# A change to a kernel

A Trainium2 kernel in raw Bass. Each change is traced through the code before it is run; then its result is given, and at the end why.

## The inputs

The reference program's inputs, by name, type and shape:

~~~text
x: float32 [6250, 256]
src: int32 [106250]
dst: int32 [106250]
L0_gnn_W_gcn: float32 [256, 64]
L0_gnn_b_gcn: float32 [64]
L0_gnn_W_out: float32 [64, 256]
L0_gnn_b_out: float32 [256]
L0_mix_w_qkv: float32 [256, 768]
L0_mix_b_qkv: float32 [768]
L0_mix_kln_g: float32 [32]
L0_mix_kln_b: float32 [32]
L0_mix_vln_g: float32 [32]
L0_mix_vln_b: float32 [32]
L0_mix_w1: float32 [256, 256]
L0_mix_b1: float32 [256]
L0_mix_w2: float32 [256, 256]
L0_mix_b2: float32 [256]
L0_ffn_Wr: float32 [256, 8]
L0_ffn_br: float32 [8]
L0_ffn_W1: float32 [8, 256, 256]
L0_ffn_b1: float32 [8, 256]
L0_ffn_g1: float32 [8, 256]
L0_ffn_be1: float32 [8, 256]
L0_ffn_m1: float32 [8, 256]
L0_ffn_v1: float32 [8, 256]
L0_ffn_W2: float32 [8, 256, 256]
L0_ffn_b2: float32 [8, 256]
L0_ffn_g2: float32 [8, 256]
L0_ffn_be2: float32 [8, 256]
L0_ffn_m2: float32 [8, 256]
L0_ffn_v2: float32 [8, 256]
L0_ffn_Wo: float32 [8, 256, 256]
L0_ffn_bo: float32 [8, 256]
L1_gnn_W: float32 [256, 256]
L1_gnn_att_src: float32 [8, 32]
L1_gnn_att_dst: float32 [8, 32]
L1_gnn_bias: float32 [256]
L1_mix_w_qkv: float32 [256, 1536]
L1_mix_w_out: float32 [512, 256]
L1_mix_b_out: float32 [256]
L1_ffn_W_gat: float32 [256, 16]
L1_ffn_att_src: float32 [4, 4]
L1_ffn_att_dst: float32 [4, 4]
L1_ffn_b_gat: float32 [16]
L1_ffn_ln_gamma: float32 [16]
L1_ffn_ln_beta: float32 [16]
L1_ffn_W1: float32 [4, 256, 512]
L1_ffn_b1: float32 [4, 512]
L1_ffn_W2: float32 [4, 512, 256]
L1_ffn_b2: float32 [4, 256]
L1_ffn_edge_index: int32 [2, 131072]
~~~

## The kernel

This version passes the check below. Parts that the changes do not touch are left out, as marked.

~~~python
import math
from contextlib import ExitStack
import concourse.bass as bass
from concourse import mybir
F32 = mybir.dt.float32
BF16 = mybir.dt.bfloat16
I32 = mybir.dt.int32
U32 = mybir.dt.uint32
ALU = mybir.AluOpType
ACT = mybir.ActivationFunctionType
AXX = mybir.AxisListType.X
ENG = mybir.EngineType
# ... lines 13 to 18 left out
TPI = 7
ITER = W // TPI
# ... lines 21 to 104 left out
class Norm:
# ... lines 106 to 120 left out
    def statistics(self, v, i):
        for j in range(TPI):
            self.tile_statistics(v, i, j)
        self.aggregate(v, i)
    def tile_statistics(self, v, i, j):
        v.bn_stats(self.stats[:, j], xtile(self.R, TPI * i + j)).then_inc(self.s_stat, 1)
    def aggregate(self, v, i):
        v.wait_ge(self.s_stat, TPI * i + TPI)
        v.sem_inc(self.s_seen, 1)
        for j in range(TPI):
            v.bn_aggr(self.mv[:, j], self.stats[:, j]).then_inc(self.s_mv, 1)
        v.wait_ge(self.s_mv, TPI * i + TPI)
        v.tensor_scalar(self.var[:, :], self.mv[:, :, 1], LN_EPS, None, ALU.add).then_inc(self.s_var, 1)
    def normalise(self, v, i):
        R = self.R
        v.wait_ge(self.s_std, i + 1)
        v.reciprocal(self.rstd[:, :], self.std[:, :]).then_inc(self.s_rstd, 1)
        v.wait_ge(self.s_rstd, i + 1)
        v.wait_ge(self.s_tp, TPI * i)
        for j in range(TPI):
            v.tensor_scalar(self.xn[:, j], xtile(R, TPI * i + j), self.mv[:, j, 0:1], self.rstd[:, j:j + 1],
                            ALU.subtract, ALU.mult).then_inc(self.s_xn, 1)
# ... lines 143 to 193 left out
class Prelude:
# ... lines 195 to 207 left out
    def store(cls, R, lo, n):
        return R.XT[:, :, :].rearrange("p c n -> p (c n)")[:, lo:lo + n]
    @classmethod
    def weights(cls, R):
        return cls.store(R, 0, C * cls.KV).rearrange("p (c n) -> p c n", c=C)
# ... lines 213 to 216 left out
        at = C * self.KV
# ... lines 218 to 277 left out
    def sync(self, s):
# ... lines 279 to 284 left out
        for n in range(W):
# ... lines 286 to 296 left out
            elif 0 <= k - len(loads) < TPI:
# ... lines 298 to 313 left out
    def tensor(self, t):
        R = self.R
        def edges(q):
            b = q % self.ROWS
            t.wait_ge(self.s_hot, q + 1)
            t.wait_ge(self.s_rows[b], 16 * GROUP * (q // self.ROWS + 1))
            if q >= 2:
                t.wait_ge(self.s_acc, GROUP * (q - 1))
            for u in range(GROUP):
                for k in range(PARTS):
                    mm = t.matmul(self.pe[:, q % 2, u * GCOL:(u + 1) * GCOL], self.hot[:, q % self.HOTS, :, u],
                                  self.rows[:, b, u, k * GCOL:(k + 1) * GCOL], start=(k == 0), stop=(k == PARTS - 1))
            mm.then_inc(self.s_sum, 1)
# ... lines 327 to 344 left out
        for n in range(W + self.LAG):
# ... lines 346 to 349 left out
            for q in self.share(n) if n < W else ():
                edges(q)
        for q in self.late(0):
            edges(q)
# ... lines 354 to 358 left out
        for q in self.late(1):
            edges(q)
# ... lines 361 to 370 left out
        for q in self.late(2):
            edges(q)
# ... lines 373 to 382 left out
        for q in self.late(3):
            edges(q)
    def scalar(self, a):
# ... lines 386 to 407 left out
        for n in range(W + 1):
# ... lines 409 to 412 left out
            if n < W:
                a.activation(R.X[:, n, :], R.X[:, n, :], ACT.Identity, bias=R.less[:, n:n + 1],
                             scale=R.more[:, n:n + 1]).then_inc(self.s_node, 1)
    def vector(self, v):
# ... lines 417 to 427 left out
        def add_edges(q):
            aws = placed(v, columns_of(acc, self.windows(ENG.DVE, q)))
            one_hot(q + self.HOTS - 1)
            v.wait_ge(self.s_sum, q + 1)
            for u, aw in enumerate(aws):
                if GROUP * q + u:
                    v.wait_ge(self.s_acc, GROUP * q + u)
                v.tensor_tensor(aw, aw, self.pe[:, q % 2, u * GCOL:(u + 1) * GCOL], ALU.add).then_inc(self.s_acc, 1)
# ... lines 436 to 478 left out
        for n in range(W + 1):
# ... lines 480 to 483 left out
            for q in self.share(n) if n < W else ():
                add_edges(q)
# ... lines 486 to 492 left out
        for q in self.late(0):
            add_edges(q)
# ... lines 495 to 509 left out
        for q in self.late(1):
            add_edges(q)
# ... lines 512 to 517 left out
        for q in self.late(2):
            add_edges(q)
# ... lines 520 to 523 left out
        for q in self.late(3):
            add_edges(q)
class Front:
# ... lines 527 to 545 left out
        at = C * Prelude.KV
# ... lines 547 to 726 left out
    def scalar(self, a):
# ... lines 728 to 745 left out
        def normalise(i, j):
            if i >= ITER:
                return
            n = TPI * i + j
            a.wait_ge(nm.s_rstd, i + 1)
            if i:
                a.wait_ge(nm.s_tp, n - TPI + 1)
            a.activation(nm.xn[:, j], R.X[:, n, :], ACT.Identity, bias=R.less[:, n:n + 1],
                         scale=nm.rstd[:, j:j + 1]).then_inc(nm.s_xn, 1)
# ... lines 755 to 777 left out
        for j in range(TPI):
            normalise(0, j)
        for n in range(W):
# ... lines 781 to 790 left out
            if j >= 2:
                normalise(i + 1, j - 2)
            if j == TPI - 1:
                normalise(i + 1, j - 1)
                normalise(i + 1, j)
# ... lines 796 to 802 left out
    def vector(self, v):
# ... lines 804 to 820 left out
        def rates(i):
# ... lines 822 to 824 left out
            st.then(v.tensor_scalar(R.more[:, TPI * i:TPI * (i + 1)], nm.rstd[:, :], 1.0, None, ALU.add))
# ... lines 826 to 1005 left out
class RouterSort:
# ... lines 1007 to 1027 left out
    def span(cls, u):
        if u < cls.UNIT1:
            lo = cls.PIECE * (u - 1)
            return max(lo, 0), max(min(lo + cls.PIECE, cls.FIRST), 0)
        k, part = divmod(u - cls.UNIT1, 3)
        lo = cls.FIRST + sum(cls.FREE + n for n in range(1, k + 1))
        if part == 0:
            return lo, lo + k + 1
        lo += k + 1 + (part - 1) * (cls.FREE // 2)
        return lo, lo + cls.FREE // 2
    @classmethod
    def turns(cls, u):
        return u is not None and cls.UNIT1 <= u < cls.COUNT0 and (u - cls.UNIT1) % 3 < 2
    @classmethod
    def rounds(cls, u):
        return sum(cls.turns(k) for k in range(u))
    @classmethod
    def where(cls, s, u):
        return (s + cls.rounds(u + 1)) % 2
# ... lines 1047 to 1060 left out
        for b in range(4):
            k = 4 * half + b
            mm = t.transpose(bank[:, b * P:(b + 1) * P], src[:, k * P:(k + 1) * P], self.R.ident[:, :])
        return mm
    def tensor_total(self, t, bank):
        t.wait_ge(self.s_cnt, W)
        return t.matmul(bank[:, 0:W], self.R.ones[:, :], self.cnt[:, :], start=True, stop=True)
    def turned(self, u, half):
        return self.key[self.where(self.span(u)[0], u)][:, half * FB // 2:(half + 1) * FB // 2]
    def compare(self, v, st, s, u):
        k, b = self.SUB[s]
        d = 1 << (b if b < self.FREE else b - self.FREE)
        src = self.key[self.where(s, u)][:, :].rearrange("p (n two d) -> p n two d", two=2, d=d)
        dst = self.key[self.where(s + 1, u)][:, :].rearrange("p (n two d) -> p n two d", two=2, d=d)
        v.tensor_tensor(dst[:, :, 0, :], src[:, :, 0, :], src[:, :, 1, :], ALU.min).then_inc(self.s_step, 1)
        st.n += 1
        st.then(v.tensor_tensor(dst[:, :, 1, :], src[:, :, 0, :], src[:, :, 1, :], ALU.max))
    def flip(self, v, st, k, tile):
        if k < self.FREE - 1:
            x = tile[:, :].rearrange("p (n q d) -> p n (q d)", q=4, d=1 << k)[:, :, 1 << k:3 << k]
            st.then(v.tensor_scalar(x, x, -1.0, None, ALU.mult))
        elif k == self.FREE - 1:
            for half in range(2):
                x = tile[:, half * FB // 2:(half + 1) * FB // 2]
                c = 8 if half else 0
                st.then(v.tensor_scalar(x, x, self.sign[:, c:c + 1], None, ALU.mult))
        else:
            c = k - self.FREE + 1
            st.then(v.tensor_scalar(tile[:, :], tile[:, :], self.sign[:, c:c + 1], None, ALU.mult))
    def build(self, v, st):
        v.wait_ge(self.s_part, 1)
        st.then(v.tensor_scalar(self.gray[:, 0:1], self.part[:, :], 1, None, ALU.arith_shift_right))
        st.then(v.tensor_tensor(self.gray[:, 1:2], self.gray[:, 0:1], self.part[:, :], ALU.bitwise_xor))
        st.then(v.tensor_scalar(self.bits[:, 0:1], self.part[:, :], 1, None, ALU.bitwise_and))
        for c in range(1, 8):
            st.then(v.tensor_scalar(self.bits[:, c:c + 1], self.gray[:, 1:2], c - 1, 1, ALU.arith_shift_right,
                                    ALU.bitwise_and))
        st.then(v.tensor_scalar(self.sign[:, 0:8], self.bits[:, :], -2.0, 1.0, ALU.mult, ALU.add))
        st.then(v.tensor_scalar(self.sign[:, 8:9], self.sign[:, 0:1], -1.0, None, ALU.mult))
        v.wait_ge(self.s_rec, 32)
        key = self.key[0][:, :].bitcast(I32)
        high = self.key[1][:, :].bitcast(I32)
        st.then(v.tensor_scalar(high, high, SPAN - 1, KEY0 >> SBITS, ALU.min, ALU.add))
        st.then(v.tensor_scalar(high, high, SBITS, None, ALU.logical_shift_left))
        st.then(v.tensor_scalar(key, key, SPAN - 1, None, ALU.min))
        st.then(v.tensor_tensor(key, key, high, ALU.bitwise_or))
        x = self.key[0][:, :].rearrange("p (n two d) -> p n two d", two=2, d=2)[:, :, 1, :]
        st.then(v.tensor_scalar(x, x, -1.0, None, ALU.mult))
    def quarter(self, u, part, lo, hi):
        at, of = (max(part - 2, 0), 2) if self.turns(u) else (part, 4)
        if self.turns(u) and part < 2:
            return range(0)
        return range(lo + (hi - lo) * at // of, lo + (hi - lo) * (at + 1) // of)
    def vector(self, v, st, u, part):
        if u == 0 and part == 2:
            self.build(v, st)
        elif 0 < u < self.COUNT0:
            if self.turns(u) and part == 2:
                v.wait_ge(self.s_back, 2 * self.rounds(u + 1))
            for s in self.quarter(u, part, *self.span(u)):
                self.compare(v, st, s, u)
                k, b = self.SUB[s]
                if b == 0 and k < self.LOG:
                    self.flip(v, st, k, self.key[self.where(s + 1, u)])
        elif self.COUNT0 <= u < self.TOTAL:
            lo = 1 + self.COUNTS * (u - self.COUNT0)
            for w in self.quarter(u, part, lo, lo + self.COUNTS):
                last = self.key[self.where(len(self.SUB), u)]
                v.wait_ge(self.s_cnt, w - 1)
                v.tensor_scalar(self.key[self.where(len(self.SUB) + 1, u)][:, :], last[:, :], self.bound(w), None,
                                ALU.is_lt, ALU.add, accum_out=self.cnt[:, w:w + 1]).then_inc(self.s_cnt, 1)
        elif u == self.TOTAL and part == 2:
            v.memset(self.cnt[:, 0:1], 0.0).then_inc(self.s_cnt, 1)
        if u < self.COUNT0 and part == 3:
            v.sem_inc(self.s_piece, 1)
    @staticmethod
    def bound(w):
        return math.ldexp(1.0 + (w * P << SBITS) / (1 << 23) % 1.0, (KEY0 >> 23) + (w * P << SBITS >> 23) - 127)
class Stage1:
    ROWS = 5
# ... lines 1141 to 1146 stand in the diff
        return GSLOTS // GROUP if k == W else -(-(-(-k * (GB + W - 2) // (W - 1))) // GROUP)
    @classmethod
    def first(cls):
        return cls.total(0)
    @classmethod
    def need(cls, n):
# ... lines 1153 to 1159 stand in the diff
                lo = mark + (cls.need(n) - mark) * (u - at) // (end - at)
                return lo, mark + (cls.need(n) - mark) * (u + 1 - at) // (end - at)
            mark, at = cls.need(n), end
        return mark, mark
    @classmethod
    def share(cls, u, k):
        lo, hi = cls.groups(u)
        return range(lo + (hi - lo) * k // 4, lo + (hi - lo) * (k + 1) // 4)
    @staticmethod
    def sorting(c, e):
        if c == ITER - 1:
            return 5 * (ITER - 1) + e
        return 5 * c + e - 1 if 1 <= e <= 5 else None
    def uses(self):
        def coming(n, what, count):
            return [(what, n, k) for k in range(count)]
        PAIRS = self.PAIRS
        out = coming(0, "mix", 4) + coming(0, "ht", 2) + coming(0, "y", PAIRS) + coming(0, "xt", PAIRS)
        out += coming(0, "lg", 1)
        for c in range(ITER):
            more = c + 1 < ITER
            for e in range(E0):
                su = self.sorting(c, e)
                turn = RouterSort.turns(su)
                out += [("sort", su, 0)] * turn
                if e == 7 and more:
                    out += coming(c + 1, "y", PAIRS)
                out += [("sort", su, 1)] * turn
                out += [("gt", c, 0), ("gt", c, 1)] * (e == 0)
                out += [("mix", c + 1, e)] * (e < 4 and more)
                if e == 6 and more:
                    out += coming(c + 1, "ht", 2)
                out += [("bo", c, e - 1)] * (1 <= e <= PAIRS)
                out += [("sum", 0, 0)] * (su == RouterSort.TOTAL + 1)
                if e == 7 and more:
                    out += coming(c + 1, "xt", PAIRS) + coming(c + 1, "lg", 1)
        return out
    def __init__(self, f, nc, R, A):
        self.nc, self.R, self.A = nc, R, A
        self.GROUPS = self.need(ITER - 1)
        self.acc = R.gacc
        PAIRS = self.PAIRS
        store = R.XT[:, :, :].rearrange("p c n -> p (c n)")
        size = E0 * C * D
        def weights(k):
            return store[:, k * size:(k + 1) * size].rearrange("p (e c d) -> p e c d", e=E0, c=C)
        self.w1, self.w2, self.wo = (weights(k) for k in range(3))
        self.wa = store[:, 3 * size:3 * size + GH * GC]
        self.s_att, self.s_att_used = f.sem("att"), f.sem("attused")
        self.mw2 = R.ahead.mw2
        self.wout = R.ahead.wout
        self.b2 = R.ahead.b2
        self.bg = R.ahead.bg
        self.wr = R.ahead.wr
        self.br = R.ahead.br
        self.bo, self.bop = R.ahead.bo, R.ahead.bop
        self.gs = f.sb("gs", [P, TPI, PARTS * 32])
        self.gb = f.sb("gb", [P, TPI, E0], BF16)
        self.bn = R.ahead.bn
        self.scale = f.sb("scale", [P, 2, E0 * C])
        self.shift = f.sb("shift", [P, 2, E0 * C])
        self.rows = f.sb("rows", [P, self.ROWS, GROUP, GPAD], BF16)
        self.hot = f.sb("hot", [P, self.HOTS, P, GROUP], BF16)
        self.count = f.sb("count", [P, P, GROUP], BF16)
        self.xm = R.ahead.xm
        self.hid = f.sb("hid", [P, C, TOK])
        self.hf = f.sb("hf", [P, TPI, GCOL])
        self.nd = f.sb("nd", [P, TPI])
        self.ht = f.sb("ht", [GCOL, TPI, P])
        self.stats = f.sb("stats", [P, TPI, 6])
        self.mv = f.sb("mv", [P, TPI, 2])
        self.var = f.sb("var", [P, TPI])
        self.std = f.sb("std", [P, TPI])
        self.rstd = f.sb("rstd", [P, TPI])
        self.xn = f.sb("xn", [P, TPI, D])
        self.xt = f.sb("xt", [P, C, TOK])
        self.lg = f.sb("lg", [P, TPI, E0])
        self.mx = f.sb("mx", [P, TPI])
        self.gate = f.sb("gate", [P, 2, TPI, E0])
        self.gt = f.sb("gt", [PARTS * 32, TPI, P], BF16)
# ... lines 1240 to 1261 left out
        self.at = {u: k for k, u in enumerate(self.uses())}
        self.free, acts = [], 0
        for what, n, k in self.uses():
            if what == "y":
                self.free.append((self.s_x, 2 * TPI * n + min(2 * k + 2, TPI)))
            elif what == "bo":
                self.free.append((self.s_x, 2 * TPI * n + TPI + min(2 * k + 2, TPI)))
            elif what == "lg":
                self.free.append((self.s_lr, n + 1))
            elif what == "sum":
# ... lines 1272 to 1333 left out
    def tensor(self, t):
# ... lines 1335 to 1344 left out
        def edges(q):
            b = q % self.ROWS
            t.wait_ge(self.s_hot, q + 1)
            t.wait_ge(self.s_rows[b], 16 * GROUP * (q // self.ROWS + 1))
            if q >= 2:
                t.wait_ge(self.s_acc, GROUP * (q - 1))
            for u in range(GROUP):
                for k in range(PARTS):
                    mm = t.matmul(self.pe[:, q % 2, u * GCOL:(u + 1) * GCOL], self.hot[:, q % self.HOTS, :, u],
                                  self.rows[:, b, u, k * GCOL:(k + 1) * GCOL], start=(k == 0), stop=(k == PARTS - 1))
            mm.then_inc(self.s_sum, 1)
# ... lines 1356 to 1371 left out
                mm = t.transpose(self.bank("ht", n, k)[0:GCOL, (j - 4 * k) * P:(j - 4 * k + 1) * P], self.hf[:, j, :],
                                 R.ident[:, :])
            mm.then_inc(self.s_side, 1)
        def rest(n, k):
            take("y", n, k)
            if k == 0:
                t.wait_ge(self.s_sa, self.free[self.at["ht", n, 1]][1])
            for j in self.pair(k):
                o = self.bank("y", n, k)[:, (j - 2 * k) * D:(j - 2 * k + 1) * D]
                for c in range(C):
                    t.matmul(o, self.hid[:, c, j * P:(j + 1) * P], self.mw2[:, c, :], start=(c == 0), stop=False)
                mm = t.matmul(o, self.ht[:, j, :], self.wout[:, :], start=False, stop=True)
            mm.then_inc(self.s_side, 1)
        def turn_rows(n, k):
            take("xt", n, k)
            t.wait_ge(self.s_xn, TPI * n + self.pair(k)[-1] + 1)
            for j in self.pair(k):
                for c in range(C):
                    o = (2 * (j - 2 * k) + c) * P
                    mm = t.transpose(self.bank("xt", n, k)[:, o:o + P], self.xn[:, j, c * P:(c + 1) * P], R.ident[:, :])
            mm.then_inc(self.s_side, 1)
        def logits(n):
            take("lg", n, 0)
            t.wait_ge(self.s_sa, self.free[self.at["xt", n, self.PAIRS - 1]][1])
            for j in range(TPI):
                for c in range(C):
                    mm = t.matmul(self.side[:, j * E0:(j + 1) * E0], self.xt[:, c, j * P:(j + 1) * P], self.wr[:, c, :],
                                  start=(c == 0), stop=(c == C - 1))
            mm.then_inc(self.s_side, 1)
        def turn_gates(n, k):
            take("gt", n, k)
            t.wait_ge(self.s_gate, n + 1)
            for j in range(4 * k, min(4 * k + 4, TPI)):
                mm = t.transpose(self.side[0:PARTS * 32, (j - 4 * k) * P:(j - 4 * k + 1) * P], self.gs[:, j, :],
                                 R.ident[:, :])
            mm.then_inc(self.s_side, 1)
        def gated_bias(n, k):
            take("bo", n, k)
            if k == 0:
                t.wait_ge(self.s_sa, self.free[self.at["gt", n, 1]][1])
            for j in self.pair(k):
                mm = t.matmul(self.side[:, (j - 2 * k) * D:(j - 2 * k + 1) * D], self.gt[:, j, :], self.bop[:, :],
                              start=True, stop=True)
            mm.then_inc(self.s_side, 1)
        def sorting(u, half):
            take("sort", u, half)
            self.sort.tensor_turn(t, u, half, self.side).then_inc(self.s_side, 1)
        def layer(c, e, l, k):
            h, fb = divmod(k, 2)
            unit = E0 * c + e
            m = 4 * (2 * unit + l) + k
            if c == 0 and l == 0 and k == 0:
                t.wait_ge(self.s_w[e], 48)
            if m >= 3:
                t.wait_ge(self.s_g, m - 2)
            if l and fb == 0:
                t.wait_ge(self.s_g, 8 * unit + 2 * h + 2)
            if e == 0 and l == 0 and fb == 0:
                t.wait_ge(self.s_sa, self.free[self.at["xt", c, (1, self.PAIRS - 1)[h]]][1])
            src = self.h1 if l else self.xt
            for i in range(C):
                mm = t.matmul(self.ph[:, m % 3, 0:HALF], (self.w1, self.w2)[l][:, e, i, fb * P:(fb + 1) * P],
                              src[:, i, h * HALF:(h + 1) * HALF], start=(i == 0), stop=(i == C - 1))
            mm.then_inc(self.s_h, 1)
        def last(c, e, k):
            unit = E0 * c + e
            q = self.PAIRS * unit + k
            if k < 2:
                t.wait_ge(self.s_g, 8 * unit + 6 + 2 * k)
            if q >= 2:
                t.wait_ge(self.s_a, TPI * ((q - 1) // self.PAIRS) + 2 * ((q - 1) % self.PAIRS))
            for j in self.pair(k):
                for i in range(C):
                    mm = t.matmul(self.po[:, q % 2, j - 2 * k, :], self.h2[:, i, j * P:(j + 1) * P],
                                  self.wo[:, e, i, :], start=(i == 0), stop=(i == C - 1))
            mm.then_inc(self.s_o, 1)
        t.wait_ge(self.s_made, 1)
        for q in range(4):
            mix(0, q)
        for k in range(2):
# ... lines 1452 to 1462 stand in the diff
                unit = E0 * c + e
                su = self.sorting(c, e)
                for q in self.share(unit, 0):
                    edges(q)
                for k in range(4):
                    if e == 7 and more:
                        rest(c + 1, k)
                    layer(c, e, 1, k)
                    if k == 2 and self.sort.turns(su):
                        sorting(su, 0)
                for q in self.share(unit, 1):
                    edges(q)
                if self.sort.turns(su):
                    sorting(su, 1)
                if e == 0:
                    turn_gates(c, 0)
                if e + 1 < E0:
                    for k in range(4):
                        layer(c, e + 1, 0, k)
                for q in self.share(unit, 2):
                    edges(q)
                if e == 0:
                    turn_gates(c, 1)
                for k in range(self.PAIRS):
                    if k == 2:
                        for q in self.share(unit, 3):
                            edges(q)
                        if 1 <= e <= self.PAIRS:
                            gated_bias(c, e - 1)
                        if su == self.sort.TOTAL + 1:
                            take("sum", 0, 0)
                            self.sort.tensor_total(t, self.side).then_inc(self.s_side, 1)
                    last(c, e, k)
                    if k == 0 and e < 4 and more:
                        mix(c + 1, e)
                    if k < 2 and e == 6 and more:
                        turn_sums(c + 1, k)
                    if k and e == 7 and more:
                        turn_rows(c + 1, k - 1)
                if e == 7 and more:
                    layer(c + 1, 0, 0, 0)
                    turn_rows(c + 1, self.PAIRS - 1)
                    layer(c + 1, 0, 0, 1)
                    logits(c + 1)
                    layer(c + 1, 0, 0, 2)
                    layer(c + 1, 0, 0, 3)
    def scalar(self, a):
        def arrived(what, n, k):
            a.wait_ge(self.s_side, self.at[what, n, k] + 1)
        def mixed(n, q):
            arrived("mix", n, q)
            fb, h = divmod(q, 2)
            a.activation(self.hid[:, fb, h * HALF:(h + 1) * HALF], self.bank("mix", n, q)[:, 0:HALF], ACT.Gelu,
                         bias=self.R.beff[:, fb:fb + 1]).then_inc(self.s_sa, 1)
        def degree_root(n):
            a.wait_ge(self.s_nd, n + 1)
            a.activation(self.nd[:, :], self.nd[:, :], ACT.Sqrt).then_inc(self.s_ndr, 1)
        def sums_turned(n, k):
            arrived("ht", n, k)
            m = min(4, TPI - 4 * k)
            a.activation(self.ht[:, 4 * k:4 * k + m, :],
                         self.bank("ht", n, k)[0:GCOL, 0:m * P].rearrange("p (j t) -> p j t", j=m), ACT.Copy)\
                .then_inc(self.s_sa, 1)
        def spread_root(n):
            a.wait_ge(self.s_var, n + 1)
            a.activation(self.std[:, :], self.var[:, :], ACT.Sqrt).then_inc(self.s_std, 1)
        def rows_turned(n, k):
            arrived("xt", n, k)
            m = len(self.pair(k))
            a.activation(self.xt[:, :, 2 * k * P:(2 * k + m) * P].rearrange("p c (j t) -> p j c t", j=m),
                         self.bank("xt", n, k)[:, 0:m * C * P].rearrange("p (j c t) -> p j c t", j=m, c=C), ACT.Copy)\
                .then_inc(self.s_sa, 1)
        def gates_exp(n):
            a.wait_ge(self.s_lg, n + 1)
            a.activation(self.lg[:, :, :], self.lg[:, :, :], ACT.Exp).then_inc(self.s_ex, 1)
        def gates_turned(n, k):
            arrived("gt", n, k)
            m = min(4, TPI - 4 * k)
            a.activation(self.gt[:, 4 * k:4 * k + m, :],
                         self.side[0:PARTS * 32, 0:m * P].rearrange("p (j t) -> p j t", j=m), ACT.Copy).then_inc(self.s_sa, 1)
# ... lines 1543 to 1571 left out
        for c in range(ITER):
            more = c + 1 < ITER
            for e in range(E0):
# ... lines 1575 to 1585 left out
                if e == 6 and more:
# ... lines 1587 to 1592 left out
                if e < 4 and more:
                    mixed(c + 1, e)
                if e == 6 and more:
                    for k in range(2):
                        sums_turned(c + 1, k)
                if e == 7 and more:
# ... lines 1599 to 1603 left out
    def vector(self, v):
# ... lines 1605 to 1621 left out
        def add_edges(qs):
            for q in qs:
                t = GROUP * (self.first() + q)
                _, ws = self.nc.values_load_multi_w_load_instructions(
                    R.gwin[0:1, t:t + GROUP], engines=(ENG.DVE,), min_val=0, max_val=W - 1,
                    skip_runtime_bounds_check_because="a count of at most W - 1 windows")
                aws = placed(v, columns_of(self.acc, ws))
                one_hot(q + self.HOTS - 1)
                v.wait_ge(self.s_sum, q + 1)
                for u, aw in enumerate(aws):
                    if GROUP * q + u:
                        v.wait_ge(self.s_acc, GROUP * q + u)
                    v.tensor_tensor(aw, aw, self.pe[:, q % 2, u * GCOL:(u + 1) * GCOL], ALU.add).then_inc(self.s_acc, 1)
# ... lines 1635 to 1664 left out
        def aggregate(n):
            v.wait_ge(self.s_bs, TPI * (n + 1))
            for j in range(TPI):
                v.bn_aggr(self.mv[:, j], self.stats[:, j]).then_inc(self.s_mv, 1)
            v.wait_ge(self.s_mv, TPI * (n + 1))
            v.tensor_scalar(self.var[:, :], self.mv[:, :, 1], LN_EPS, None, ALU.add).then_inc(self.s_var, 1)
        def deviation(n):
            v.wait_ge(self.s_std, n + 1)
            st.then(v.reciprocal(self.rstd[:, :], self.std[:, :]))
            if n:
                v.wait_ge(self.s_side, self.at["xt", n - 1, self.PAIRS - 1] + 1)
        def normalise(n, k):
            for j in self.pair(k):
                v.tensor_scalar(self.xn[:, j], x(n, j), self.mv[:, j, 0:1], self.rstd[:, j:j + 1], ALU.subtract,
                                ALU.mult).then_inc(self.s_xn, 1)
# ... lines 1680 to 1690 left out
            st.then(v.tensor_reduce(self.mx[:, :], self.lg[:, :, :], AXX, ALU.add))
            st.then(v.reciprocal(self.mx[:, :], self.mx[:, :]))
            st.then(v.tensor_tensor(self.gate[:, n % 2], self.lg[:, :, :], wide, ALU.mult))
            if n:
                v.wait_ge(self.s_side, self.at["gt", n - 1, 1] + 1)
            g4 = self.gs[:, :, :].rearrange("p j (k e) -> p j k e", e=32)
            def every(x):
                return x.unsqueeze(2).to_broadcast([P, TPI, PARTS, E0])
            st.then(v.tensor_copy(self.gb[:, :, :], self.gate[:, n % 2]))
            st.then(v.tensor_copy(g4[:, :, :, 0:E0], every(self.gb[:, :, :])))
            st.then(v.tensor_tensor(self.lg[:, :, :], self.gate[:, n % 2], self.gb[:, :, :], ALU.subtract))
            st.then(v.tensor_copy(self.gb[:, :, :], self.lg[:, :, :]))
            st.then(v.tensor_copy(g4[:, :, :, E0:2 * E0], every(self.gb[:, :, :])))
            st.then(v.tensor_tensor(self.lg[:, :, :], self.lg[:, :, :], self.gb[:, :, :], ALU.subtract))
            st.then(v.tensor_copy(g4[:, :, :, 2 * E0:3 * E0], every(self.lg[:, :, :])))
            v.sem_inc(self.s_gate, 1)
        def add_bias(n, k):
            arrived("bo", n, k)
            before = E0 * n + k + (k < 2)
            for j in self.pair(k):
                v.wait_ge(self.s_a, TPI * before + j + 1)
                v.tensor_tensor(x(n, j), x(n, j), self.side[:, (j - 2 * k) * D:(j - 2 * k + 1) * D], ALU.add)\
                    .then_inc(self.s_x, 1)
        def weighted(c, e, k):
            unit = E0 * c + e
            q = self.PAIRS * unit + k
            v.wait_ge(self.s_o, q + 1)
            if e == 0 and k == 0:
                v.wait_ge(self.s_x, 2 * TPI * c + TPI)
            if e == k + 1 + (k < 2):
                v.wait_ge(self.s_x, 2 * TPI * c + TPI + self.pair(k)[-1] + 1)
            for j in self.pair(k):
                if e >= 1:
                    v.wait_ge(self.s_a, TPI * (unit - 1) + j + 1)
                v.scalar_tensor_tensor(x(c, j), self.po[:, q % 2, j - 2 * k, :], self.gate[:, c % 2, j, e:e + 1], x(c, j),
                                       ALU.mult, ALU.add).then_inc(self.s_a, 1)
        def extra_columns(k, c):
            v.wait_ge(self.s_att, 16 * (k + 2))
            st.then(v.tensor_tensor(self.wa, R.wext[:, c, 0:GH * GC], R.att[:, :], ALU.mult))
            v.sem_inc(self.s_att_used, 1)
            o = GH * GC + k * GH
            st.then(v.tensor_reduce(R.wext[:, c, o:o + GH], self.wa.rearrange("p (h c) -> p h c", h=GH), AXX, ALU.add))
        def final_statistics(n, js):
            for j in js:
                v.wait_ge(self.s_a, TPI * E0 * n + TPI * (E0 - 1) + j + 1)
                v.bn_stats(self.last_stats[:, j], x(n, j)).then_inc(self.s_ls, 1)
        def kept_statistics(n, js):
            v.wait_ge(self.s_ls, TPI * n + js[-1] + 1)
            for j in js:
                v.bn_aggr(self.last_mv[:, j], self.last_stats[:, j]).then_inc(self.s_lm, 1)
            for j in js:
                v.wait_ge(self.s_lm, TPI * n + j + 1)
                v.tensor_copy(R.spread[:, bass.ds(win[n][j], 1), :].rearrange("p a d -> p (a d)"), self.last_mv[:, j])\
                    .then_inc(self.s_lk, 1)
        st.then(v.tensor_tensor(self.wout[GCN:GCOL, :], self.wout[GCN:GCOL, :], self.b2[GCN:GCOL, :], ALU.add))
        v.sem_inc(self.s_made, 1)
        scale, shift, bn = self.scale, self.shift, self.bn
        st.then(v.tensor_scalar(scale[:, :, :], bn[:, :, 4, :], BN_EPS, None, ALU.add))
        v.sem_inc(self.s_bn, 1)
        gather_sums(0, 0)
        v.wait_ge(self.s_bnr, 1)
        st.then(v.reciprocal(scale[:, :, :], scale[:, :, :]))
        st.then(v.tensor_tensor(scale[:, :, :], scale[:, :, :], bn[:, :, 1, :], ALU.mult))
        st.then(v.tensor_tensor(shift[:, :, :], bn[:, :, 0, :], bn[:, :, 3, :], ALU.subtract))
        st.then(v.tensor_tensor(shift[:, :, :], shift[:, :, :], scale[:, :, :], ALU.mult))
        st.then(v.tensor_tensor(shift[:, :, :], shift[:, :, :], bn[:, :, 2, :], ALU.add))
        v.sem_inc(self.s_scaled, 1)
        finish_sums(0)
        st.then(v.memset(self.gs[:, :, :], 0.0))
        st.then(v.tensor_copy(self.bop[:, :], self.bo[:, :]))
        for k in range(1, PARTS):
            st.then(v.tensor_tensor(self.bo[:, :], self.bo[:, :], self.bop[:, :], ALU.subtract))
            for b in range(k, PARTS):
                st.then(v.tensor_copy(self.bop[32 * b:32 * (b + 1), :], self.bo[32 * b:32 * (b + 1), :]))
        v.tensor_copy(self.count[:, :, :], R.iota[:, :].unsqueeze(2).to_broadcast([P, P, GROUP])).then_inc(self.s_cnt, 1)
        v.wait_ge(self.s_cnt, 1)
        for q in range(self.HOTS - 1):
            one_hot(q)
        take_rest(0)
        aggregate(0)
# ... lines 1771 to 1777 stand in the diff
                unit = E0 * c + e
                su = self.sorting(c, e)
                add_edges(self.share(unit, 0))
                if e == 0:
                    weigh_gates(c)
                if e == 6 and more:
                    gather_sums(c + 1, self.share(unit, 0).stop)
                if e == 7 and more:
                    take_rest(c + 1)
                if su is not None:
                    self.sort.vector(v, sst, su, 0)
                if e == 3 and 2 <= c < 4:
                    extra_columns(0, c - 2)
                if e in (3, 5) and c == 5:
# ... lines 1792 to 1817 stand in the diff
                        v.wait_ge(self.s_side, self.at["sum", 0, 0] + 1)
                        v.tensor_copy(R.fstart[:, :], self.side[:, 0:W]).then_inc(self.s_total, 1)
                    if e == E0 - 1 and not more:
                        if k:
                            kept_statistics(c, self.pair(k - 1))
# ... lines 1823 to 1828 stand in the diff
class RouterTables:
    J = -(-(-(-(FSLOTS + TURN) // P) * P) // P)
    def __init__(self, f, nc, R):
        self.nc, self.R = nc, R
        J = self.J
        self.si = f.sb("qsi", [P, W], I32)
        self.bi = f.sb("qbi", [P, W], I32)
        self.row = f.sb("qrow", [P, 3, W])
        self.key = f.sb("qkey", [P, W])
        self.col = f.sb("qcol", [P, 4, P])
        self.rank = f.sb("qrank", [P, 1])
        self.less = f.sb("qless", [P, W])
        self.move = f.sb("qmove", [P, W])
        self.order = f.sb("qorder", [P, 3, W])
        self.named = f.sb("qnamed", [1, 2, W], I32)
        self.one = f.sb("qone", [P, W])
        self.ends = f.sb("qends", [P, W])
        self.gaps = f.sb("qgaps", [P, 2, W])
        self.slot_i = f.sb("qslot_i", [P, J], I32)
        self.slot = f.sb("qslot", [P, J])
        at = C * Stage2.KV + 2 * J * P
        self.cmp, self.mul = (Stage2.store(R, at + k * J * (W - 1), J * (W - 1)).rearrange("p (j w) -> p j w", j=J)
                              for k in range(2))
        self.win = f.sb("qwin", [P, J])
        self.blk = f.sb("qblk", [P, J])
        self.off = f.sb("qoff", [P, J])
        self.blk_i = f.sb("qblk_i", [P, J], U32)
        self.win_i = f.sb("qwin_i", [J, P], I32)
        self.s_wins, self.s_wint, self.s_wini = (f.sem(n) for n in ("qwins", "qwint", "qwini"))
        self.edge = f.sb("qedge", [P, J, P], I32)
        self.srci = f.sb("qsrci", [P, 2, P], I32)
        self.dsti = f.sb("qdsti", [P, 2, P], I32)
        at = C * Stage2.KV
        self.srcf, self.dstf = (Stage2.store(R, at + k * J * P, J * P).rearrange("p (j e) -> p j e", e=P) for k in range(2))
        self.dstb = f.sb("qdstb", [P, J, P], BF16)
        self.src_ix = f.sb("qsrc_ix", [P, J * P], U32)
        self.dst_rel = f.sb("qdst_rel", [P, J * P], BF16)
        self.pt = f.ps("qpt", [P, 2, 512])
        self.pc = f.ps("qpc", [P, 512])
        self.po = f.ps("qpo", [P, 512])
        (self.s_made, self.s_step, self.s_keyed, self.s_columns, self.s_moved, self.s_ordered, self.s_tabbed, self.s_cut,
         self.s_split, self.s_turned, self.s_put, self.s_out, self.s_short) = (f.sem(n) for n in (
            "qmade", "qstep", "qkeyed", "qcolumns", "qmoved", "qordered", "qtabbed", "qcut", "qsplit", "qturned", "qput",
            "qout", "qshort"))
        self.s_gath = [f.sem(f"qgath{j}") for j in range(J)]
    def pool(self, g):
        g.iota(self.slot_i[:, :], pattern=[[P, self.J]], base=0, channel_multiplier=1).then_inc(self.s_made, 1)
        g.memset(self.one[:, :], 1.0).then_inc(self.s_made, 1)
        g.wait_ge(self.s_tabbed, 1)
        for j in range(self.J):
            g.indirect_dma_start(self.edge[:, j], None, self.R.fkeys,
                                 bass.IndirectOffsetOnAxis(self.blk_i[:, j:j + 1], 0)).then_inc(self.s_gath[j], 16)
    def keys(self, v, st):
        R, row, last = self.R, self.row, W - 1
        v.wait_ge(self.s_made, 2)
        st.then(v.tensor_copy(self.slot[:, :], self.slot_i[:, :]))
        st.then(v.tensor_copy(self.si[:, :], R.fstart[:, :]))
        st.then(v.tensor_scalar(self.bi[:, :], self.si[:, :], 7, None, ALU.arith_shift_right))
        st.then(v.tensor_copy(row[:, 0, :], self.bi[:, :]))
        st.then(v.tensor_tensor(row[:, 1, 0:last], row[:, 0, 1:W], row[:, 0, 0:last], ALU.subtract))
        st.then(v.tensor_scalar(row[:, 1, last:W], row[:, 0, last:W], -1.0, float(FB - 1), ALU.mult, ALU.add))
        st.then(v.tensor_scalar(row[:, 1, :], row[:, 1, :], 1.0, None, ALU.add))
        st.then(v.tensor_copy(row[:, 2, :], R.iota[:, 0:W]))
        st.then(v.scalar_tensor_tensor(self.key[:, :], row[:, 1, :], 64.0, row[:, 2, :], ALU.mult, ALU.add))
        st.then(v.memset(self.key[:, last:W], float(1 << 20)))
        v.sem_inc(self.s_keyed, 1)
    def ranks(self, v, st):
        v.wait_ge(self.s_columns, 1)
        st.then(v.tensor_copy(self.col[0:W, :, :], self.pc[0:W, 0:4 * P].rearrange("p (k e) -> p k e", k=4)))
        st.then(v.tensor_scalar(self.less[0:W, :], self.key[0:W, :], self.col[0:W, 3, 0:1], None, ALU.is_lt, ALU.add,
                                accum_out=self.rank[0:W, 0:1]))
        st.then(v.tensor_scalar(self.move[0:W, :], self.R.iota[0:W, 0:W], self.rank[0:W, 0:1], None, ALU.is_equal))
        v.sem_inc(self.s_moved, 1)
    def places(self, v, st):
        order, last, J = self.order, W - 1, self.J
        v.wait_ge(self.s_ordered, 1)
        st.then(v.tensor_copy(order[:, :, :], self.po[:, 0:3 * W].rearrange("p (k w) -> p k w", k=3)))
        st.then(v.tensor_copy(self.named[0:1, 0, :], order[0:1, 2, :]))
        st.then(v.tensor_copy(self.named[0:1, 1, :], self.po[0:1, 3 * W:4 * W]))
        st.then(v.tensor_tensor_scan(self.ends[:, :], self.one[:, :], order[:, 1, :], 0.0, ALU.mult, ALU.add))
# ... lines 1909 to 1985 left out
def table1(nc, R, A):
    EXT = GROW + GH
    KV = 2 * HEADS * HC1
    with Phase(nc, "tab1") as f:
# ... lines 1990 to 2001 left out
        with nc.Block() as block:
# ... lines 2003 to 2032 left out
            def _(v):
                st = Steps(v, s_st)
                def normalise(i):
                    for j in range(TPI):
                        n = TPI * i + j
                        if i:
                            v.wait_ge(nm.s_tp, n - TPI + 1)
                        v.tensor_scalar(nm.xn[:, j], xtile(R, n), R.spread[:, n, 0:1], rstd[:, n:n + 1], ALU.subtract,
                                        ALU.mult).then_inc(nm.s_xn, 1)
                        if i == ITER - 1 and j:
                            rt.put(v, range(j - 1, j))
# ... lines 2044 to 2046 left out
                normalise(0)
                qst = Steps(v, rt.s_step)
                rt.keys(v, qst)
                for i in range(ITER):
                    if i + 1 < ITER:
                        normalise(i + 1)
# ... lines 2053 to 2119 left out
class Stage2:
# ... lines 2121 to 2136 left out
    def store(cls, R, lo, n):
        return R.XT[:, :, :].rearrange("p c n -> p (c n)")[:, lo:lo + n]
    @classmethod
    def weights(cls, R):
        return cls.store(R, 0, C * cls.KV).rearrange("p (c n) -> p c n", c=C)
# ... lines 2142 to 2144 left out
        at = C * self.KV
# ... lines 2146 to 2213 left out
    def sync(self, s):
# ... lines 2215 to 2219 left out
        def features(n):
            if n - self.XTB >= W:
                s.wait_ge(self.s_mix, n - self.XTB - W + 1)
            elif n >= self.XTB:
# ... lines 2224 to 2542 left out
def router_table(nc, R, A):
    FX = FH * FC
    EXT = FX + 2 * FH
    with Phase(nc, "rtab") as f:
# ... lines 2547 to 2562 left out
        with nc.Block() as block:
# ... lines 2564 to 2659 left out
            def _(a):
                def normalise(i, j):
                    if i >= ITER:
                        return
                    n = TPI * i + j
                    a.wait_ge(nm.s_rstd, i + 1)
                    if i:
                        a.wait_ge(nm.s_tp, n - TPI + 1)
                    a.activation(nm.xn[:, j], R.X[:, n, :], ACT.Identity, bias=less[:, j:j + 1],
                                 scale=nm.rstd[:, j:j + 1]).then_inc(nm.s_xn, 1)
                nm.scalar_root(a, 0)
                for j in range(TPI):
                    normalise(0, j)
                nm.scalar_root(a, 1)
                for i in range(ITER):
                    for j in range(TPI):
                        nm.scalar_copy(a, i, j)
                        if j >= 2:
                            normalise(i + 1, j - 2)
                    for j in range(TPI - 2, TPI):
                        normalise(i + 1, j)
# ... lines 2681 to 2699 left out
class Stage3:
# ... lines 2701 to 2717 left out
    def total(cls, k):
        return cls.GROUPS if k == W else -(-(-(-k * (FB + W - 2) // (W - 1))) // GROUP)
# ... lines 2720 to 2755 left out
        self.py = f.ps("py", [P, 2, 512])
# ... lines 2757 to 2917 left out
    def scalar(self, a):
# ... lines 2919 to 2975 left out
        for u in range(len(self.judged)):
# ... lines 2977 to 2979 left out
            elif self.ready[u] + 1 >= self.GROUPS:
# ... lines 2981 to 3219 left out
def build(nc, A, out):
# ... lines 3221 to 3233 left out
    with Phase(nc, "all") as f, ExitStack() as late:
# ... lines 3235 to 3246 left out
        with Phase(nc, "graph") as g:
# ... lines 3248 to 3258 left out
            with Phase(nc, "gcn") as h, ExitStack() as ahead:
                R.gacc = h.sb("acc", [P, W, GCOL])
                with Phase(nc, "kv") as kv:
                    R.kvsum = kv.sb("sum", [P, 512])
                    R.less = kv.sb("less", [P, W])
                    R.more = kv.sb("more", [P, W])
# ... lines 3265 to 3343 left out
~~~

## The check

Each version is built for the chip and then run in the instruction-level simulator with its race detector on. The run must end, and the outputs must be finite and agree with the reference within bounds. A version can fail by a data race, a semaphore race, a deadlock, NaN or inf, wrong values, a read of memory that it has not written, or a refusal by the build. The simulator fills memory that was never written with NaN and refuses most reads of bytes that still belong to an earlier tile.

## Change 1, to the kernel above

~~~diff
--- before.py
+++ after.py
@@ -1141,6 +1141,7 @@
     HOTS = 3
     PAIRS = -(-TPI // 2)
     UNITS = ITER * E0
+    HEAD = 4
     @classmethod
     def total(cls, n):
         k = TPI * (n + 1)
@@ -1153,7 +1154,7 @@
         return cls.total(n) - cls.first()
     @classmethod
     def groups(cls, u):
-        mark, at = cls.need(0), 0
+        mark, at = cls.HEAD, 0
         for n in range(1, ITER):
             end = E0 * (n - 1) + 6
             if u < end:
@@ -1452,11 +1453,15 @@
             turn_sums(0, k)
         for k in range(self.PAIRS):
             rest(0, k)
+        for q in range(self.HEAD // 2):
+            edges(q)
         for k in range(self.PAIRS):
             turn_rows(0, k)
         logits(0)
         for k in range(4):
             layer(0, 0, 0, k)
+        for q in range(self.HEAD // 2, self.HEAD):
+            edges(q)
         for c in range(ITER):
             more = c + 1 < ITER
             for e in range(E0):
@@ -1771,7 +1776,9 @@
         deviation(0)
         for k in range(self.PAIRS):
             normalise(0, k)
+        add_edges(range(self.HEAD // 2))
         take_logits(0)
+        add_edges(range(self.HEAD // 2, self.HEAD))
         for c in range(ITER):
             more = c + 1 < ITER
             for e in range(E0):
@@ -1792,26 +1799,27 @@
                     extra_columns(1, e // 2 - 1)
                 if e < TPI and c:
                     final_statistics(c - 1, (e,))
-                elif c:
+                elif c and not more:
                     kept_statistics(c - 1, range(TPI))
+                if e == 7 and more:
+                    aggregate(c + 1)
                 add_edges(self.share(unit, 1))
                 if e == 6 and more:
                     finish_sums(c + 1)
-                if e == 7 and more:
-                    aggregate(c + 1)
                 if su is not None:
                     self.sort.vector(v, sst, su, 1)
+                if e == 7 and more:
+                    deviation(c + 1)
+                    normalise(c + 1, 0)
                 add_edges(self.share(unit, 2))
                 if su is not None:
                     self.sort.vector(v, sst, su, 2)
-                if e == 7 and more:
-                    deviation(c + 1)
                 for k in range(self.PAIRS):
                     if k == 2:
                         add_edges(self.share(unit, 3))
                         if 1 <= e <= self.PAIRS:
                             add_bias(c, e - 1)
-                    if e == 7 and more:
+                    if k and e == 7 and more:
                         normalise(c + 1, k)
                     weighted(c, e, k)
                     if k == 1 and su == self.sort.KEEP:
@@ -1823,6 +1831,8 @@
                         final_statistics(c, self.pair(k))
                     if k == 1 and su is not None:
                         self.sort.vector(v, sst, su, 3)
+                if e == 7 and c and more:
+                    kept_statistics(c - 1, range(TPI))
                 if e == 7 and more:
                     take_logits(c + 1)
         kept_statistics(ITER - 1, self.pair(self.PAIRS - 1))
~~~

### Trace

1. The hunks in order.
 - `HEAD = 4` is a new class constant.
 - `groups` starts `mark` at `cls.HEAD` instead of `cls.need(0)`.
 - Tensor: `edges(0)`, `edges(1)` go after `rest(0, *)`, and `edges(2)`, `edges(3)` after `layer(0, 0, 0, *)`. They touch `pe`, `hot`, `rows`, `s_hot`, `s_rows`, `s_acc`, `s_sum`.
 - Vector: `add_edges` for 0,1 goes before `take_logits(0)` and for 2,3 after it. It touches `acc`, `pe`, `hot`.
 - Vector, e == 7: `aggregate(c + 1)` goes ahead of share 1. `deviation(c + 1)` and `normalise(c + 1, 0)` go ahead of share 2, and the loop's `normalise` skips k = 0.
 - `kept_statistics(c - 1, ...)` stays in place only in the last iteration; otherwise it goes after the PAIRS loop. It touches `last_stats`, `last_mv`, `R.spread`, `s_lm`, `s_lk`.

2. Is every group still run exactly once? `need(0) = total(0) - first() = 0`, so groups formerly started at 0. Now the four head groups come first, and unit 0 has `lo = 4 + (need(1) - 4) * 0 // 6 = 4`. Unit 5 ends at `need(1)`. Unit 6 has mark = `need(1)`, at = 6, as before. Both engines call the same `share`, so the sequence is 0,1,2,3,4,... on each. This needs `need(1) >= 4`; the slot constants are left out, so the number cannot be formed. Nothing printed points below 4.

3. Do the head's waits on the tensor queue meet their increments?
 - `edges(0)` and `edges(1)` need `s_hot` 1 and 2. The vector runs `for q in range(self.HOTS - 1): one_hot(q)`, which is 0 and 1, before `take_rest(0)`.
 - Neither waits on `s_acc`, since q < 2.
 - `edges(2)` needs `s_hot` 3, from `one_hot(2)` inside `add_edges(0)`, and `s_acc >= GROUP`, from `add_edges(0)`.
 - `edges(3)` needs `one_hot(3)` from `add_edges(1)`, and `s_acc >= 2 * GROUP`.
 
 `rows` has 5 slots, so q = 0..3 each use a slot's first fill, with wait value `16 * GROUP`. The queue issuing those loads is left out, and it is not changed by the diff.

4. Can tensor and vector block each other in the head? The vector runs `normalise(0, *)`, then `add_edges(0)`, which waits `s_sum` 1. The tensor issues `edges(0)` after `rest(0, 3)`, which needs only bank releases from `take_rest(0)`, earlier on the vector. The tensor then waits in `turn_rows(0, k)` on `s_xn`, already incremented before `add_edges(0)`. `logits(0)` feeds `take_logits(0)`, which follows `add_edges(1)` on the vector, and `edges(1)` precedes `logits(0)` on the tensor. If the scalar's `gates_exp(0)` precedes the activations for `layer(0, 0, 0, *)`, it waits on `s_lg`, which the vector reaches without `edges(2)`. `add_edges(2)` waits `s_sum` 3, issued after the four layers. No cycle appears.

5. Is `acc` safe against the sums of iteration 0? `gather_sums(0, 0)` and `finish_sums(0)` precede the head on the vector queue. `total` is a rounded-up bound on the groups covering the first seven windows, so by that bound groups from `first()` on concern later windows. Successive head adds carry `v.wait_ge(self.s_acc, GROUP * q + u)`, so each add waits for the one before. A zero-valued wait is skipped only for the first.

6. Is `pe` free in the head? `pe[:, 0]` and `pe[:, 1]` are written by `edges(0)` and `edges(1)` with no bank wait. `mix`, `ht`, `y` and `xt` use `self.bank(what, n, k)`, while gates, logits and biases use `self.side`. If `bank` lends a `pe` bank during iteration 0, the new matmuls would fall between `y` and `xt` in that bank. In the old order `logits(0)` waited on the last `xt` copy before any `edges`; the first two head groups no longer stand behind that wait. The body of `bank` is left out, so this cannot be settled. The Trainium skill's PSUM page says two engines on one bank and quadrant at once raise an error, so a lent bank would matter. No printed line shows such lending.

7. Is the zero-region rule met in `pe`? Within one group, each column slice opens with `start=(k == 0)` and finishes its PARTS matmuls before the next u begins. Completed slices are not accumulated again, so clearing the bits costs nothing. Groups 0 and 1 use different second indices of `pe`.

8. `aggregate(c + 1)` early: its wait `s_bs >= TPI * (n + 1)` must come from `take_rest(c + 1)`, called earlier in the same e == 7 unit. The tensor issues all `rest(c + 1, k)` before `share(unit, 1)`, so the `y` banks do not depend on the later adds. `mv` was last read by `normalise(c, *)` eight units earlier in queue order.

9. `deviation(c + 1)` before share 2: it waits `s_std`, written by scalar `spread_root`, which waits `s_var` from the moved `aggregate`. Could the scalar stand before `spread_root` on work that the tensor issues after share 2? With e == 7 and `more`, `e + 1 < E0` is false and `sorting(c, 7)` is None. After share 2 come only `last`, `turn_rows` and layers of c + 1. `last` is consumed by the vector; the `rows_turned` copies and those layers themselves need this `std`. So no scalar item that legally precedes `spread_root` needs them, and the cycle question closes.

10. `normalise(c + 1, 0)` early: `rstd` is finished by `st.then`, and the wait on `self.at["xt", n - 1, self.PAIRS - 1] + 1` protects `xn`. `s_xn` still rises in order k = 0, then 1, 2, 3. `turn_rows(c + 1, 0)` waits for 7n + 2 as before.

11. `kept_statistics` late: `final_statistics(c - 1, (e,))` fills `last_stats` for e = 0..6, and the copy now runs after the e == 7 loop. The next writer is `final_statistics(c, (0,))` in unit (c + 1, 0), later on the same queue and after the `s_lm` waits, so every `bn_aggr` read is finished. In the last iteration `elif c and not more` runs at e == 7 before `final_statistics(c, self.pair(k))`. Calls are c - 1 = 0..ITER - 2, once each, so `s_lm` counts stay aligned. `win[c - 1]` was already used after `take_rest(c + 1)` in the old order; where its registers are loaded is left out.

12. Forecast. The printed dependencies close: group numbering, head handshakes, statistics reuse and the earlier scalar wait. The riskiest new access is `edges(0)` and `edges(1)` writing `pe` before the iteration-0 `xt` turns; their reuse is closed by `t.wait_ge(self.s_acc, GROUP * (q - 1))`, but a loan through `bank` is unseen. If that exists, a data race would be the first failure. On the printed lines a pass is the likelier result.

Verdict before the run: it passes the check (chance of passing: 62 in 100).

### Result

The version passed the check. It also gave the right result on a Trainium2 chip.

## Why change 1 passed

A near version deadlocked:

~~~text
DeadlockException: Deadlock detected!
simulate(): machine quiescent with 5 timeline(s) still parked — deadlock:
  Core 0: DVE waits for an instruction of its own.
  Core 0: DVE is stuck at I-109702 (FusedRegOps, just before kernel.py:1748): st1_lm (Sem148) is 37 and must be >= 43. DVE I-21842 (BNStatsAggregate, kernel.py:1745) would add 1, but comes 9 instructions after this wait, on the same engine; 11 more instructions would add to it.
[cut]
~~~

From that version to this one:

~~~diff
--- before.py
+++ after.py
@@ -1800,4 +1800,6 @@
                 if e < TPI and c:
                     final_statistics(c - 1, (e,))
+                elif c and not more:
+                    kept_statistics(c - 1, range(TPI))
                 if e == 7 and more:
                     aggregate(c + 1)
@@ -1830,5 +1832,5 @@
                     if k == 1 and su is not None:
                         self.sort.vector(v, sst, su, 3)
-                if e == 7 and c:
+                if e == 7 and c and more:
                     kept_statistics(c - 1, range(TPI))
                 if e == 7 and more:
~~~

The easiest place to break was `kept_statistics`, which the change delays past the `k` loop. In the last iteration that loop already contains `kept_statistics(c, self.pair(k - 1))`, whose waits count `s_lm` from `TPI * n`. The statistics of iteration c - 1 must therefore be aggregated first. The line that keeps this right is `elif c and not more:`: it runs the older call ahead of the loop when no iteration follows, and `if e == 7 and c and more:` delays it only otherwise.

The near version delayed it always. Its message fits exactly: after 5 full calls `s_lm` is 35, the two `bn_aggr` of iteration 6's first pair make 37, and the following wait asks for 7 * 6 + 0 + 1 = 43. The missing 7 increments belong to iteration 5's call, later on the same engine. With the 5 of the remaining pairs that leaves 12, which is the message's one plus 11 more.

The deciding rule comes from code and message: a wait on a queue cannot be met by an increment placed behind it on that queue. In the earlier passing kernel, `elif c:` ran before the loop in every iteration after the first. For the other iterations, the later call still precedes `final_statistics(c, (0,))` of the next unit, so `last_stats` is not overwritten early.

The trace in hindsight. The forecast was right. Step 11 decided it: it placed `elif c and not more` before the last iteration's loop and kept the `s_lm` counts aligned, though step 12 named `pe` as the riskier place. Step 4 is false in "needs only bank releases from `take_rest(0)`": earlier on the same queue `rest(0, 0)` has `t.wait_ge(self.s_sa, ...)` for the `ht` copies, in iteration 0 `rest` takes no bank release from `take_rest(0)`, and `edges` itself waits on `s_hot` and `s_rows`. Step 9 is false in "come only `last`, `turn_rows` and layers of c + 1": the `edges` of share 3 and `logits(c + 1)` also come after share 2; its conclusion stands, since the vector consumes those `edges` and the logits need this `std` themselves. In step 12 the quoted `s_acc` wait guards q >= 2 only, so it does not order groups 0 and 1 against a lent bank. Steps 2, 6, 8, 9 and 11 rested partly on left-out lines. The pass settles the `pe` loan and `need(1)` doubts for this build and its simulated schedule; the correct chip result agrees for that run.

To carry over. When a call that counts a semaphore per iteration is moved later on its queue, check the last iteration separately: a later iteration's call there may wait for a total that includes the moved increments.
